# A change to a kernel

A Trainium2 kernel in Tile for eight cores. Each change is traced through the code before it is run; then its result is given, and at the end why.

## The kernel

This version passes the check below.

~~~python
import numpy as np
import ml_dtypes
import concourse.bass as bass
import concourse.tile as tile
from concourse import mybir
F32 = mybir.dt.float32
BF = mybir.dt.bfloat16
ET = mybir.EngineType
MAN = {ET.PE, ET.DVE, ET.Activation, ET.SP}
U32 = mybir.dt.uint32
ALU = mybir.AluOpType
ACT = mybir.ActivationFunctionType
AX = mybir.AxisListType
NB = 16
GB = 8
NG = 2
W = 46
S = 47
K = 16
C = 64
D = 128
L = 750
TW = GB * W
TS = GB * S
NJ = 16
STARTS = [max(0, 48 * j - 8) for j in range(15)] + [L - 64]
HB = GB // 2
HW = HB * W
P4 = TS // 4
def input_shard_spec():
    return {"x": (("core_a", "core_b", "hbm"), None, None)}
def _consts():
    bf = ml_dtypes.bfloat16
    ident = np.eye(128, dtype=np.float32)
    cen = ident - 1.0 / 128
    ones = np.ones((128, 1), np.float32) / 128
    msk = np.zeros((128, 8), np.float32)
    for b in range(8):
        msk[b * 16:(b + 1) * 16, b] = 1
    iota = np.tile(np.arange(8, dtype=np.float32)[None], (128, 1))
    perm = np.zeros((128, 48), np.float32)
    for kp in range(16):
        k = 2 * (kp % 8) + kp // 8
        perm[2 * k + 1, kp] = 1
        perm[2 * k, 32 + kp] = 1
    c = np.concatenate([ident, cen, ones, ones, msk, iota, perm], axis=1).astype(bf)
    sel = np.zeros((66, 16, 64), np.float32)
    p = np.arange(64)
    for kp in range(16):
        par, kk = kp // 8, kp % 8
        k = 2 * kk + par
        sel[kp, kp] = 1
        sel[32 + kp, kp] = 1
        sel[64, kp] = 1
        sel[65, kp] = k - p
    base = np.zeros((2, GB, W), np.float32)
    for w in range(W):
        base[0, :, w] = 16 * w - STARTS[w // 3]
    base[1] = 1
    pos = np.arange(S, dtype=np.float32)[:, None]
    div = np.exp(np.arange(0, D, 2, dtype=np.float32) * np.float32(-np.log(10000.0) / D))
    pe = np.zeros((S, D), np.float32)
    pe[:, 0::2] = np.sin(pos * div)
    pe[:, 1::2] = np.cos(pos * div)
    return c, sel.reshape(66, -1).astype(bf), base.reshape(2, -1).astype(bf), np.ascontiguousarray(pe.T)
def kernel(tc, ins, outs):
    nc = tc.nc
    x = ins["x"]
    out = outs[0]
    c_np, sel_np, base_np, pe_np = _consts()
    c_dr = nc.inline_tensor(c_np, "k_consts")
    sel_dr = nc.inline_tensor(sel_np, "k_sel")
    base_dr = nc.inline_tensor(base_np, "k_base")
    pe_dr = nc.inline_tensor(pe_np, "k_pe")
    with (
        tc.tile_pool(name="const", bufs=1) as cp,
        tc.tile_pool(name="work", bufs=2) as wp,
        tc.tile_pool(name="psA", bufs=4, space=bass.MemoryType.PSUM) as psA,
        tc.tile_pool(name="psB", bufs=4, space=bass.MemoryType.PSUM) as psB,
        tc.tile_pool(name="dram", bufs=2, space=bass.MemoryType.DRAM) as dp,
    ):
        pools = (psA, psB)
        def ps(shape, dt=F32, g=1):
            return pools[g].tile(shape, dt, tag="g", name="psg")
        xw, xb, R = [], [], []
        for g in range(NG):
            xw.append(cp.tile([W, GB, K * C], BF, name=f"xw{g}"))
            xb.append(cp.tile([128, HB, NJ, C], BF, name=f"xb{g}"))
            R.append(cp.tile([66, TW], BF, name=f"R{g}"))
        def load_xw(g):
            for h in range(2):
                b0 = g * GB + h * HB
                nc.sync.dma_start(
                    xw[g][:, h * HB:(h + 1) * HB, :],
                    x[b0:b0 + HB, 0:W * K, :].rearrange("b (w k) c -> w b (k c)", k=K))
        def load_xb(g):
            x0 = x[0:1, 0:1, :]
            for b in range(HB):
                for h in range(2):
                    bb = g * GB + h * HB + b
                    nc.sync.dma_start(
                        xb[g][h * 64:(h + 1) * 64, b, 1:15, :],
                        bass.AP(x0.tensor, bb * L * C + STARTS[1] * C, [[C, 64], [48 * C, 14], [1, C]]))
            for j in (0, 15):
                for h in range(2):
                    b0 = g * GB + h * HB
                    (nc.scalar if g == 0 else nc.sync).dma_start(
                        xb[g][h * 64:(h + 1) * 64, :, j, :],
                        x[b0:b0 + HB, STARTS[j]:STARTS[j] + 64, :].rearrange("b p c -> p b c"))
        warm = cp.tile([128, 512], BF)
        nc.vector.memset(warm[:], 0.0)
        for i in range(9):
            pw = ps([128, 512])
            nc.tensor.matmul(pw[:], lhsT=warm[:, 0:128], rhs=warm[:], start=True, stop=True)
        def fill(ap, reps):
            sh = list(ap.shape)
            n = 1
            for v in sh[1:]:
                n *= v
            rhs = warm[:, 0:n]
            if len(sh) == 3:
                rhs = rhs.rearrange("p (a b) -> p a b", a=sh[1])
            for _ in range(reps):
                nc.tensor.matmul(ap, lhsT=warm[:, 0:sh[0]], rhs=rhs, start=True, stop=True)
        load_xw(0)
        cst = cp.tile([128, 322], BF)
        nc.scalar.dma_start(cst[:], c_dr[:, :])
        ident = cst[:, 0:128]
        cen = cst[:, 128:256]
        ones1 = cst[:, 256:257]
        msk8 = cst[:, 258:266]
        iota8 = cst[:, 266:274]
        perm = cst[0:32, 274:322]
        wo = cp.tile([32, C * K], BF)
        nc.scalar.dma_start(wo[:], ins["L0_tok_w_off"].rearrange("o c k -> o (c k)"))
        boffr = cp.tile([32, 1], BF)
        nc.gpsimd.dma_start(boffr[:], ins["L0_tok_b_off"].rearrange("(o f) -> o f", f=1))
        sel = cp.tile([66, 16, 64], BF)
        nc.scalar.dma_start(sel[:], sel_dr[:, :].rearrange("p (k l) -> p k l", k=16))
        for g in range(NG):
            nc.vector.memset(R[g][0:64, :], 0.0)
            nc.gpsimd.dma_start(R[g][64:66, :], base_dr[:, :])
        wot = cp.tile([128, 8, 128], BF)
        nc.vector.memset(wot[:], 0.0)
        load_xb(0)
        load_xw(1)
        wd = cp.tile([128, C * K], BF)
        nc.gpsimd.dma_start(wd[:], ins["L0_tok_w_def"].rearrange("o c k -> o (c k)"))
        wqkv = cp.tile([128, 3, 128], BF)
        for i, n in enumerate(("Wq", "Wk", "Wv")):
            nc.gpsimd.dma_start(wqkv[:, i, :], ins["L0_attn_" + n][:, :])
        w1a = cp.tile([16, 256], BF)
        nc.gpsimd.dma_start(w1a[:], ins["L0_attn_W1"][:, :])
        pe_t = cp.tile([128, S], F32)
        nc.gpsimd.dma_start(pe_t[:], pe_dr[:, :])
        misc = cp.tile([13, 128], BF)
        nc.gpsimd.dma_start(misc[0:8, :], ins["L0_ffn_b1"][:, :])
        nc.gpsimd.dma_start(misc[8:9, :], ins["L0_ffn_sb1"].rearrange("(o f) -> o f", o=1))
        nc.gpsimd.dma_start(misc[9:10, :], ins["L0_tok_b_def"].rearrange("(o f) -> o f", o=1))
        nc.gpsimd.dma_start(misc[10:11, :], ins["L0_tok_cls_token"].rearrange("a o f -> (a o) f"))
        nc.gpsimd.dma_start(
            misc[11:12, :].rearrange("o (b h) -> o b h", h=16),
            ins["L0_attn_b1"].rearrange("(o f) -> o f", o=1).unsqueeze(1).broadcast_to([1, 8, 16]))
        nc.gpsimd.dma_start(
            misc[12:13, :].rearrange("o (b h) -> o b h", h=16),
            ins["L0_attn_W2"][:, :].unsqueeze(1).broadcast_to([1, 8, 16]))
        gwr = cp.tile([8, 128], BF)
        nc.gpsimd.dma_start(gwr[:], ins["L0_ffn_gate_w"][:, :])
        b2a = cp.tile([128, 128], BF)
        nc.gpsimd.memset(b2a[:], 0.0)
        nc.gpsimd.dma_start(b2a[0:8, :], ins["L0_ffn_b2"][:, :])
        nc.gpsimd.dma_start(b2a[32:33, :], ins["L0_ffn_sb2"].rearrange("(o f) -> o f", o=1))
        mhalf = cp.tile([128, 4], F32)
        nc.gpsimd.memset(mhalf[:], -0.5)
        w1 = cp.tile([128, 9, 128], BF)
        w2 = cp.tile([128, 9, 128], BF)
        cts = []
        for g in range(NG):
            ct = cp.tile([128, TS], BF, name=f"ct{g}")
            nc.gpsimd.memset(ct[:], 0.0)
            nc.gpsimd.memset(ct[32:33, :], 1.0)
            cts.append(ct)
        def load_ffn():
            nc.sync.dma_start(w1[:, 0:8, :], ins["L0_ffn_w1"].rearrange("e h f -> h e f"))
            nc.sync.dma_start(w1[:, 8, :], ins["L0_ffn_sw1"][:, :])
            nc.sync.dma_start(w2[:, 0:8, :], ins["L0_ffn_w2"].rearrange("e h f -> h e f"))
            nc.sync.dma_start(w2[:, 8, :], ins["L0_ffn_sw2"][:, :])
        boff = cp.tile([48, 1], F32)
        pt = ps([48, 1])
        nc.tensor.matmul(pt[:], lhsT=perm, rhs=boffr[:], start=True, stop=True)
        nc.vector.tensor_copy(boff[:], pt[:])
        wor = cp.tile([32, 8, 128], BF)
        nc.vector.tensor_copy(
            wor[:].rearrange("o kk (par c) -> o kk par c", par=2),
            wo[:].rearrange("o (c kk par) -> o kk par c", par=2, c=C))
        pt = ps([128, 8, 32], BF)
        for kk in range(8):
            nc.tensor.transpose(pt[:, kk, :], wor[:, kk, :], ident[0:32, 0:32])
        ptv = pt[:].rearrange("p kk (k q t) -> p kk q k t", q=2, t=2)
        for t in range(2):
            o0 = 0 if t == 1 else 32
            nc.vector.tensor_copy(
                wot[:, :, o0:o0 + 16].rearrange("p kk (q k) -> p kk q k", q=2), ptv[:, :, :, :, t])
        st = [dict(), dict()]
        def s_xpose(g):
            d = st[g]
            xT = d["xT"] = wp.tile([128, GB, 8, W], BF, tag="xT", name="xT")
            for b2 in range(GB // 2):
                pt = ps([128, 2, 8, W], BF, g)
                for i in range(2):
                    for kk in range(8):
                        nc.tensor.transpose(
                            pt[:, i, kk, :], xw[g][:, b2 * 2 + i, kk * 128:(kk + 1) * 128], ident[0:W, 0:W])
                if b2 % 2 == 0:
                    nc.scalar.copy(xT[:, b2 * 2:b2 * 2 + 2], pt[:])
                else:
                    nc.vector.tensor_copy(xT[:, b2 * 2:b2 * 2 + 2], pt[:])
                yield
        def s_off(g):
            d = st[g]
            xT = d["xT"]
            po = ps([128, GB, W], F32, g)
            fill(po[:], 5 if g == 0 else 3)
            for kk in range(8):
                nc.tensor.matmul(po[:], lhsT=wot[:, kk, :], rhs=xT[:, :, kk, :], start=(kk == 0), stop=(kk == 7))
            pof = po[:].rearrange("p b w -> p (b w)")
            r = R[g]
            ady = wp.tile([48, TW], F32, tag="ady", name="ady")
            nc.scalar.activation(ady[32:48, :], pof[32:48, :], ACT.Abs, bias=boff[32:48, :])
            nc.vector.tensor_scalar(r[0:16, :], pof[0:16, :], boff[0:16, :], None, op0=ALU.add)
            wyn = wp.tile([48, TW], BF, tag="wyn", name="wyn")
            nc.vector.tensor_scalar(wyn[32:48, :], ady[32:48, :], 1.0, 1.0, op0=ALU.min, op1=ALU.subtract)
            nc.vector.scalar_tensor_tensor(
                r[32:48, :], in0=pof[0:16, :], scalar=boff[0:16, :], in1=r[0:16, :], op0=ALU.add, op1=ALU.subtract)
            wyd = dp.tile([16, TW], BF, tag="wyd", name="wyd")
            nc.sync.dma_start(wyd[:], wyn[32:48, :])
            wyb = d["wyb"] = wp.tile([128, 8, TW], BF, tag="wyb", name="wyb")
            for par in range(2):
                nc.sync.dma_start(
                    wyb[par * 64:(par + 1) * 64],
                    wyd[par * 8:par * 8 + 8, :].unsqueeze(0).broadcast_to([64, 8, TW]))
            yield
        def s_hat(g):
            d = st[g]
            r = R[g]
            H = d["H"] = wp.tile([128, 16, HW], BF, tag="H", name="H")
            for k2 in range(8):
                pd = ps([128, 2, HW], F32, g)
                if k2 == 0:
                    fill(pd[:], 6 if g == 0 else 1)
                for i in range(2):
                    for h in range(2):
                        nc.tensor.matmul(
                            pd[h * 64:(h + 1) * 64, i, :], lhsT=sel[:, k2 * 2 + i, :],
                            rhs=r[:, h * HW:(h + 1) * HW], start=True, stop=True)
                ab = wp.tile([128, 2, HW], BF, tag="ab", name="ab", bufs=4)
                nc.scalar.activation(ab[:], pd[:], ACT.Abs)
                nc.vector.tensor_scalar(
                    H[:, k2 * 2:k2 * 2 + 2, :], ab[:], 1.0, 1.0, op0=ALU.min, op1=ALU.subtract)
                yield
        def s_interp(g):
            d = st[g]
            H, wyb = d["H"], d["wyb"]
            val = d["val"] = wp.tile([128, GB, 8, W], BF, tag="val", name="val")
            for b in range(HB):
                pv = [ps([128, 8, W], F32, g) for _ in range(2)]
                for j in range(NJ):
                    w0 = 3 * j
                    n = min(3, W - w0)
                    for h in range(2):
                        for par in range(2):
                            nc.tensor.matmul(
                                pv[h][par * 64:(par + 1) * 64, :, w0:w0 + n], lhsT=xb[g][h * 64:(h + 1) * 64, b, j, :],
                                rhs=H[h * 64:(h + 1) * 64, par * 8:par * 8 + 8, b * W + w0:b * W + w0 + n],
                                start=True, stop=True)
                for h in range(2):
                    bb = h * HB + b
                    nc.vector.tensor_tensor(val[:, bb], pv[h][:], wyb[:, :, bb * W:(bb + 1) * W], op=ALU.mult)
                yield
        def s_conv(g):
            d = st[g]
            val = d["val"]
            pc = ps([128, GB, W], F32, g)
            fill(pc[:], 2)
            for kk in range(8):
                nc.tensor.matmul(pc[:], lhsT=wdt[:, kk, :], rhs=val[:, :, kk, :], start=(kk == 0), stop=(kk == 7))
            h = d["h"] = wp.tile([128, GB, S], BF, tag="h", name="h")
            nc.gpsimd.tensor_copy(h[:, :, 0:1], clsc[:].unsqueeze(1).broadcast_to([128, GB, 1]))
            nc.vector.tensor_tensor(
                h[:, :, 1:S], pc[:], posb[:, 1:S].unsqueeze(1).broadcast_to([128, GB, W]), op=ALU.add)
            yield
        def s_ln(g, key):
            d = st[g]
            hf = d[key][:].rearrange("p b s -> p (b s)")
            pc = ps([128, TS], F32, g)
            fill(pc[:], 2)
            nc.tensor.matmul(pc[:], lhsT=cen, rhs=hf, start=True, stop=True)
            sq = wp.tile([128, TS], BF, tag="sq", name="sq")
            nc.scalar.activation(sq[:], pc[:], ACT.Square)
            xc = wp.tile([128, TS], BF, tag="xc", name="xc")
            nc.scalar.copy(xc[:], pc[:])
            yield
            pb = ps([128, TS], F32, g)
            fill(pb[:], 2)
            pvr = ps([P4, 4], F32, g)
            for j in range(4):
                nc.tensor.matmul(pvr[:, j:j + 1], lhsT=sq[:, j * P4:(j + 1) * P4], rhs=ones1, start=True, stop=True)
            ve = wp.tile([P4, 4], F32, tag="ve", name="ve")
            nc.vector.tensor_scalar(ve[:], pvr[:], 1e-5, None, op0=ALU.add)
            rs = wp.tile([P4, 4], BF, tag="rs", name="rs")
            nc.gpsimd.tensor_tensor(rs[:], ve[:], mhalf[0:P4, :], op=ALU.pow)
            yield
            fill(pb[:], 3)
            for j in range(4):
                nc.tensor.matmul(
                    pb[:, j * P4:(j + 1) * P4], lhsT=rs[:, j:j + 1].broadcast_to([P4, 128]),
                    rhs=ident[0:P4, 0:P4], start=True, stop=True)
            xn = d["xn"] = wp.tile([128, TS], BF, tag="xn", name="xn")
            nc.vector.tensor_tensor(xn[:], pb[:], xc[:], op=ALU.mult)
            yield
        def s_pre(g):
            d = st[g]
            xn = d["xn"]
            phq = ps([128, 2, 64], F32, g)
            for i in range(2):
                for b in range(GB):
                    nc.tensor.matmul(
                        phq[:, i, 0:S], lhsT=ublk[i][:, b * 128:(b + 1) * 128],
                        rhs=xn[:, b * S:(b + 1) * S], start=(b == 0), stop=(b == GB - 1))
            hqk = wp.tile([128, 2, S], BF, tag="hqk", name="hqk")
            nc.vector.tensor_copy(hqk[:, 0, :], phq[:, 0, 0:S])
            nc.vector.tensor_scalar(hqk[:, 1, :], phq[:, 1, 0:S], mcol[:, 11:12], None, op0=ALU.add)
            yield
            pp = ps([128, TS], F32, g)
            nc.tensor.matmul(pp[:], lhsT=amat[:], rhs=xn[:], start=True, stop=True)
            pT = wp.tile([128, TS], BF, tag="pT", name="pT")
            nc.scalar.copy(pT[:], pp[:])
            yield
            hid = wp.tile([128, S, S], BF, tag="hid", name="hid")
            pS = d["pS"] = ps([S, S, GB], F32, g)
            def est(ka, kb):
                for k in range(ka, kb):
                    nc.tensor.matmul(
                        pS[:, k, :], lhsT=hid[:, k, :], rhs=w2blk[:], start=False, stop=True, skip_group_check=True)
            for ci, k0 in enumerate(range(0, S, 10)):
                n = min(10, S - k0)
                pp2 = ps([128, 10, S], F32, g)
                nc.tensor.matmul(
                    pp2[:, 0:n, :], lhsT=ident, rhs=hqk[:, 0:1, :].broadcast_to([128, n, S]), start=True, stop=False)
                nc.tensor.matmul(
                    pp2[:, 0:n, :], lhsT=ident, rhs=hqk[:, 1, k0:k0 + n].unsqueeze(2).broadcast_to([128, n, S]),
                    start=False, stop=True)
                nc.scalar.activation(hid[:, k0:k0 + n, :], pp2[:, 0:n, :], ACT.Tanh)
                if ci == 1:
                    for b in range(GB):
                        nc.tensor.matmul(
                            pS[:, :, b], lhsT=pT[:, b * S:(b + 1) * S], rhs=xn[:, b * S:(b + 1) * S], start=(b == 0),
                            stop=False, skip_group_check=True)
                yield
                if ci >= 2:
                    est(k0 - 20, k0 - 10)
            est(30, 40)
            vsb = d["vsb"] = wp.tile([S, GB, 128], BF, tag="vsb", name="vsb")
            for q in range(2):
                pvv = ps([S, 4, 128], F32, g)
                for i in range(4):
                    b = q * 4 + i
                    nc.tensor.matmul(pvv[:, i, :], lhsT=xn[:, b * S:(b + 1) * S], rhs=wvt[:], start=True, stop=True)
                if q == 0:
                    est(40, 47)
                nc.scalar.copy(vsb[:, q * 4:q * 4 + 4, :], pvv[:])
            yield
        def s_soft(g):
            d = st[g]
            pS, vsb, h = d["pS"], d["vsb"], d["h"]
            pSv = pS[:].rearrange("q k b -> q b k")
            mx = wp.tile([S, GB], BF, tag="mx", name="mx")
            nc.vector.tensor_reduce(mx[:], pSv, axis=AX.X, op=ALU.max, negate=True)
            nc.tensor.matmul(
                pS[:], lhsT=ident[0:S, 0:S], rhs=mx[:].unsqueeze(1).broadcast_to([S, S, GB]), start=False, stop=True,
                skip_group_check=True)
            sd = wp.tile([S, GB, S], BF, tag="sd", name="sd")
            nc.scalar.activation(sd[:], pSv, ACT.Exp)
            yield
            sm = wp.tile([S, GB], F32, tag="sm", name="sm")
            nc.vector.tensor_reduce(sm[:], sd[:], axis=AX.X, op=ALU.add)
            rc = wp.tile([S, GB], F32, tag="rc", name="rc")
            nc.vector.reciprocal(rc[:], sm[:])
            at = wp.tile([S, GB, S], BF, tag="at", name="at")
            nc.vector.tensor_tensor(at[:], sd[:], rc[:].unsqueeze(2).broadcast_to([S, GB, S]), op=ALU.mult)
            yield
            pT2 = ps([S, GB, 64], BF, g)
            for b in range(GB):
                nc.tensor.transpose(pT2[:, b, 0:S], at[:, b, :], ident[0:S, 0:S])
            att = wp.tile([S, GB, S], BF, tag="att", name="att")
            nc.vector.tensor_copy(att[:], pT2[:, :, 0:S])
            yield
            pav = ps([128, GB, S], F32, g)
            for b in range(GB):
                nc.tensor.matmul(pav[:, b, :], lhsT=vsb[:, b, :], rhs=att[:, b, :], start=True, stop=True)
            h2 = d["h2"] = wp.tile([128, GB, S], BF, tag="h2", name="h2")
            nc.vector.tensor_tensor(h2[:], pav[:], h[:], op=ALU.add)
            yield
        def s_gate(g):
            d = st[g]
            xn = d["xn"]
            ct = cts[g]
            xnv = xn[:].rearrange("p (t j) -> p j t", j=4)
            pg = ps([P4, 4, 8], F32, g)
            for j in range(4):
                nc.tensor.matmul(pg[:, j, :], lhsT=xnv[:, j, :], rhs=gwt[:], start=True, stop=True)
            lg = wp.tile([P4, 4, 8], F32, tag="lg", name="lg")
            nc.vector.tensor_copy(lg[:], pg[:])
            yield
            m8 = wp.tile([P4, 4, 8], F32, tag="m8", name="m8")
            i8 = wp.tile([P4, 4, 8], U32, tag="i8", name="i8")
            for j in range(4):
                nc.vector.max(m8[:, j, :], lg[:, j, :])
            dl = wp.tile([P4, 4, 8], F32, tag="dl", name="dl")
            nc.vector.tensor_tensor(dl[:], lg[:], m8[:, :, 0:1].broadcast_to([P4, 4, 8]), op=ALU.subtract)
            ex = wp.tile([P4, 4, 8], F32, tag="ex", name="ex")
            nc.scalar.activation(ex[:], dl[:], ACT.Exp)
            for j in range(4):
                nc.vector.max_index(i8[:, j, :], m8[:, j, :], lg[:, j, :])
            yield
            if8 = wp.tile([P4, 4, 2], F32, tag="if8", name="if8")
            nc.vector.tensor_copy(if8[:], i8[:, :, 0:2])
            mk = wp.tile([P4, 4, 2, 8], F32, tag="mk", name="mk")
            nc.vector.tensor_tensor(
                mk[:], iota8[0:P4].unsqueeze(1).unsqueeze(1).broadcast_to([P4, 4, 2, 8]),
                if8[:].unsqueeze(3).broadcast_to([P4, 4, 2, 8]), op=ALU.is_equal)
            mks = wp.tile([P4, 4, 8], F32, tag="mks", name="mks")
            nc.vector.tensor_tensor(mks[:], mk[:, :, 0, :], mk[:, :, 1, :], op=ALU.add)
            yield
            em = wp.tile([P4, 4, 8], F32, tag="em", name="em")
            nc.vector.tensor_tensor(em[:], ex[:], mks[:], op=ALU.mult)
            sm = wp.tile([P4, 4], F32, tag="gsm", name="gsm")
            nc.vector.tensor_reduce(sm[:], em[:], axis=AX.X, op=ALU.add)
            nc.vector.tensor_scalar(sm[:], sm[:], 1e-20, None, op0=ALU.add)
            rc = wp.tile([P4, 4], F32, tag="grc", name="grc")
            nc.vector.reciprocal(rc[:], sm[:])
            cb = wp.tile([P4, 4, 8], BF, tag="cb", name="cb")
            nc.vector.tensor_tensor(cb[:], em[:], rc[:].unsqueeze(2).broadcast_to([P4, 4, 8]), op=ALU.mult)
            yield
            pct = ps([8, 4, 128], BF, g)
            for j in range(4):
                nc.tensor.transpose(pct[:, j, 0:P4], cb[:, j, :], ident[0:P4, 0:P4])
            nc.vector.tensor_copy(ct[0:8, :].rearrange("e (t j) -> e j t", j=4), pct[:, :, 0:P4])
            yield
        def s_moe(g):
            d = st[g]
            xn, h2 = d["xn"], d["h2"]
            ct = cts[g]
            h1 = wp.tile([128, 9, TS], BF, tag="h1", name="h1")
            py = ps([P4, 4, 128], F32, g)
            order = (8, 0, 1, 2, 3, 4, 5, 6, 7)
            def yacc(lv, rhs, start=False, stop=False):
                v = lv.rearrange("p (t j) -> p j t", j=4)
                for j in range(4):
                    nc.tensor.matmul(
                        py[:, j, :], lhsT=v[:, j, :], rhs=rhs, start=start and j == 0, stop=stop,
                        skip_group_check=True)
            done = []
            for e in order:
                pz = ps([128, TS], F32, g)
                nc.tensor.matmul(pz[:], lhsT=w1[:, e, :], rhs=xn[:], start=True, stop=True)
                nc.scalar.activation(h1[:, e, :], pz[:], ACT.Relu, bias=mcol[:, e:e + 1])
                if e < 8:
                    pcb = ps([128, TS], F32, 0)
                    nc.tensor.matmul(
                        pcb[:], lhsT=ident[:, e:e + 1].broadcast_to([128, 128]), rhs=ct[:], start=True, stop=True)
                    cbe = pcb[:]
                    nc.vector.tensor_tensor(h1[:, e, :], h1[:, e, :], cbe, op=ALU.mult)
                if e == 8:
                    yacc(h2[:].rearrange("p b s -> p (b s)"), ident, start=True)
                    yacc(ct[:], b2a[:])
                done.append(e)
                if len(done) > 2:
                    yacc(h1[:, done[-3], :], w2[:, done[-3], :])
                yield
            tail = done[-2:]
            for e in tail:
                yacc(h1[:, e, :], w2[:, e, :], stop=(e == 7))
                yield
            o = d["o"] = wp.tile([P4, 4, 128], BF, tag="o", name="o")
            nc.vector.tensor_copy(o[:, 0:2], py[:, 0:2])
            nc.scalar.copy(o[:, 2:4], py[:, 2:4])
            yield
        outv = out.rearrange("(r g b) s d -> g r (b s d)", r=8, g=NG)
        def s_send(g):
            o = st[g]["o"]
            every = cp.tile([P4, 8, 512], BF, name=f"every{g}")
            with tc.collective(replica_groups=[list(range(8))], shared_outs=[every[:]], sems=1) as cc:
                (recv,) = cc.sems
                inc = cc.remote_dma_broadcast_einops(
                    every[:], o[:].rearrange("p j d -> p (j d)"), remote_sem=recv, repeat="R p f -> S p R f")
                cc.wait_inc(recv, inc, acquire=[every[:]])
            nc.sync.dma_start(outv[g].rearrange("r (p f) -> p r f", p=P4), every[:])
            yield
        def chain(*gens):
            for gen in gens:
                yield from gen
        def run(gen):
            for _ in gen:
                pass
        def mix(*gens):
            live = list(gens)
            while live:
                for q in list(live):
                    if next(q, live) is live:
                        live.remove(q)
        with tc.manual_schedule(engines=MAN):
            run(s_xpose(0))
            wdt = cp.tile([128, 8, 128], BF)
            wdr = cp.tile([128, 8, 128], BF)
            nc.vector.tensor_copy(
                wdr[:].rearrange("o kk (par c) -> o kk par c", par=2),
                wd[:].rearrange("o (c kk par) -> o kk par c", par=2, c=C))
            run(s_off(0))
            run(s_hat(0))
            pt = ps([128, 8, 128], BF)
            for kk in range(8):
                nc.tensor.transpose(pt[:, kk, :], wdr[:, kk, :], ident)
            nc.vector.tensor_copy(wdt[:], pt[:])
            pt = ps([128, 13], BF)
            nc.tensor.transpose(pt[:], misc[:], ident[0:13, 0:13])
            mcol = cp.tile([128, 13], F32)
            nc.vector.tensor_copy(mcol[:], pt[:])
            posb = cp.tile([128, S], F32)
            nc.vector.tensor_scalar(posb[:], pe_t[:], mcol[:, 9:10], None, op0=ALU.add)
            clsc = cp.tile([128, 1], F32)
            nc.vector.tensor_scalar(clsc[:], pe_t[:, 0:1], mcol[:, 10:11], None, op0=ALU.add)
            w2blk = cp.tile([128, 8], BF)
            nc.vector.tensor_scalar(w2blk[:], msk8, mcol[:, 12:13], None, op0=ALU.mult)
            pa = ps([128, 128])
            nc.tensor.matmul(pa[:], lhsT=wqkv[:, 0, :], rhs=wqkv[:, 1, :], start=True, stop=True)
            amat = cp.tile([128, 128], BF)
            nc.scalar.activation(amat[:], pa[:], ACT.Copy, scale=float(D) ** -0.5)
            pt = ps([128, 128], BF)
            nc.tensor.transpose(pt[:], wqkv[:, 2, :], ident)
            wvt = cp.tile([128, 128], BF)
            nc.vector.tensor_copy(wvt[:], pt[:])
            pt = ps([128, 2, 16], BF)
            for i in range(2):
                nc.tensor.transpose(pt[:, i, :], w1a[:, i * 128:(i + 1) * 128], ident[0:16, 0:16])
            w1t = cp.tile([128, 2, 16], BF)
            nc.vector.tensor_copy(w1t[:], pt[:])
            ublk = []
            for i in range(2):
                pu = ps([128, 16])
                nc.tensor.matmul(pu[:], lhsT=wqkv[:, i, :], rhs=w1t[:, i, :], start=True, stop=True)
                ub = cp.tile([128, 8 * 144], BF, name=f"ublk{i}")
                nc.vector.memset(ub[:], 0.0)
                nc.vector.tensor_copy(
                    ub[:].rearrange("p (b f) -> p b f", f=144)[:, :, 0:16],
                    pu[:].unsqueeze(1).broadcast_to([128, 8, 16]))
                ublk.append(ub)
            pt = ps([128, 8], BF)
            nc.tensor.transpose(pt[:], gwr[:], ident[0:8, 0:8])
            gwt = cp.tile([128, 8], BF)
            nc.vector.tensor_copy(gwt[:], pt[:])
            run(s_xpose(1))
            load_xb(1)
            run(s_off(1))
            load_ffn()
            mix(s_interp(0), s_hat(1))
            run(s_conv(0))
            mix(s_ln(0, "h"), s_interp(1))
            run(s_conv(1))
            mix(s_pre(0), s_ln(1, "h"))
            mix(chain(s_soft(0), s_ln(0, "h2")), s_pre(1))
            mix(chain(s_gate(0)), chain(s_soft(1)))
            mix(chain(s_moe(0)), chain(s_ln(1, "h2"), s_gate(1)))
            run(s_send(0))
            run(s_moe(1))
            run(s_send(1))
~~~

## The check

Each version is built for the chip and then run in the instruction-level simulator with its race detector on. The run must end, and the outputs must be finite and agree with the reference within bounds. A version can fail by a data race, a semaphore race, a deadlock, NaN or inf, wrong values, a read of memory that it has not written, or a refusal by the build. The simulator fills memory that was never written with NaN and refuses most reads of bytes that still belong to an earlier tile. Tile gives a tile its slot at its first write; tiles of one tag take their slots in the order in which the code first writes them, while other ready work may be reordered; a deadlock over slots is found when the kernel is built. The race detector takes semaphore waits and drains, with what follows from them, as order. Queue order serves between TensorE's matmuls and transposes, except in the row-tile case below; on another engine it does not order a compute instruction's write after an earlier compute instruction's read, whatever the distance. It also counts as data races, when nothing orders them, two engines on one PSUM bank and 32-partition quadrant, reads included; two matmuls from different row tiles of one tiling mode into one bank and quadrant; and two Pool instructions in which different Q7 cores both read or both write the same 16 partitions, the cores being counted from each operand's start partition. A wait on an engine's compute instruction covers its earlier compute instructions. Most reads of SBUF or PSUM bytes last written under another tensor's name are refused, padding included.

## Change 1, to the kernel above

~~~diff
--- before.py
+++ after.py
@@ -43,7 +43,6 @@
         k = 2 * (kp % 8) + kp // 8
         perm[2 * k + 1, kp] = 1
         perm[2 * k, 32 + kp] = 1
-    c = np.concatenate([ident, cen, ones, ones, msk, iota, perm], axis=1).astype(bf)
     sel = np.zeros((66, 16, 64), np.float32)
     p = np.arange(64)
     for kp in range(16):
@@ -62,16 +61,18 @@
     pe = np.zeros((S, D), np.float32)
     pe[:, 0::2] = np.sin(pos * div)
     pe[:, 1::2] = np.cos(pos * div)
-    return c, sel.reshape(66, -1).astype(bf), base.reshape(2, -1).astype(bf), np.ascontiguousarray(pe.T)
+    c = np.concatenate([ident, cen, ones, ones, msk, iota, perm], axis=1).astype(bf)
+    pet = np.ascontiguousarray(pe.T).astype(np.float32).view(bf)
+    c = np.ascontiguousarray(np.concatenate([c, pet], axis=1)).view(np.float32)
+    return c, sel.reshape(66, -1).astype(bf), np.concatenate([base.reshape(2, -1)] * 2, axis=1).astype(bf)
 def kernel(tc, ins, outs):
     nc = tc.nc
     x = ins["x"]
     out = outs[0]
-    c_np, sel_np, base_np, pe_np = _consts()
+    c_np, sel_np, base_np = _consts()
     c_dr = nc.inline_tensor(c_np, "k_consts")
     sel_dr = nc.inline_tensor(sel_np, "k_sel")
     base_dr = nc.inline_tensor(base_np, "k_base")
-    pe_dr = nc.inline_tensor(pe_np, "k_pe")
     with (
         tc.tile_pool(name="const", bufs=1) as cp,
         tc.tile_pool(name="work", bufs=2) as wp,
@@ -82,11 +83,12 @@
         pools = (psA, psB)
         def ps(shape, dt=F32, g=1):
             return pools[g].tile(shape, dt, tag="g", name="psg")
-        xw, xb, R = [], [], []
+        xw, xb = [], []
+        Rt = cp.tile([66, NG, TW], BF, name="Rt")
+        R = [Rt[:, 0, :], Rt[:, 1, :]]
         for g in range(NG):
             xw.append(cp.tile([W, GB, K * C], BF, name=f"xw{g}"))
             xb.append(cp.tile([128, HB, NJ, C], BF, name=f"xb{g}"))
-            R.append(cp.tile([66, TW], BF, name=f"R{g}"))
         def load_xw(g):
             for h in range(2):
                 b0 = g * GB + h * HB
@@ -104,7 +106,7 @@
             for j in (0, 15):
                 for h in range(2):
                     b0 = g * GB + h * HB
-                    (nc.scalar if g == 0 else nc.sync).dma_start(
+                    nc.sync.dma_start(
                         xb[g][h * 64:(h + 1) * 64, :, j, :],
                         x[b0:b0 + HB, STARTS[j]:STARTS[j] + 64, :].rearrange("b p c -> p b c"))
         warm = cp.tile([128, 512], BF)
@@ -123,36 +125,34 @@
             for _ in range(reps):
                 nc.tensor.matmul(ap, lhsT=warm[:, 0:sh[0]], rhs=rhs, start=True, stop=True)
         load_xw(0)
-        cst = cp.tile([128, 322], BF)
-        nc.scalar.dma_start(cst[:], c_dr[:, :])
+        cstf = cp.tile([128, 161 + S], F32)
+        nc.scalar.dma_start(cstf[:], c_dr[:, :])
+        cst = cstf[:].bitcast(BF)
         ident = cst[:, 0:128]
         cen = cst[:, 128:256]
         ones1 = cst[:, 256:257]
         msk8 = cst[:, 258:266]
         iota8 = cst[:, 266:274]
         perm = cst[0:32, 274:322]
+        pe_t = cstf[:, 161:161 + S]
         wo = cp.tile([32, C * K], BF)
         nc.scalar.dma_start(wo[:], ins["L0_tok_w_off"].rearrange("o c k -> o (c k)"))
         boffr = cp.tile([32, 1], BF)
         nc.gpsimd.dma_start(boffr[:], ins["L0_tok_b_off"].rearrange("(o f) -> o f", f=1))
         sel = cp.tile([66, 16, 64], BF)
         nc.scalar.dma_start(sel[:], sel_dr[:, :].rearrange("p (k l) -> p k l", k=16))
-        for g in range(NG):
-            nc.vector.memset(R[g][0:64, :], 0.0)
-            nc.gpsimd.dma_start(R[g][64:66, :], base_dr[:, :])
+        nc.vector.memset(Rt[0:64], 0.0)
+        nc.gpsimd.dma_start(Rt[64:66], base_dr[:, :].rearrange("p (g n) -> p g n", g=NG))
         wot = cp.tile([128, 8, 128], BF)
         nc.vector.memset(wot[:], 0.0)
-        load_xb(0)
-        load_xw(1)
         wd = cp.tile([128, C * K], BF)
-        nc.gpsimd.dma_start(wd[:], ins["L0_tok_w_def"].rearrange("o c k -> o (c k)"))
+        nc.scalar.dma_start(wd[:], ins["L0_tok_w_def"].rearrange("o c k -> o (c k)"))
         wqkv = cp.tile([128, 3, 128], BF)
         for i, n in enumerate(("Wq", "Wk", "Wv")):
-            nc.gpsimd.dma_start(wqkv[:, i, :], ins["L0_attn_" + n][:, :])
+            nc.scalar.dma_start(wqkv[:, i, :], ins["L0_attn_" + n][:, :])
+        load_xb(0)
         w1a = cp.tile([16, 256], BF)
         nc.gpsimd.dma_start(w1a[:], ins["L0_attn_W1"][:, :])
-        pe_t = cp.tile([128, S], F32)
-        nc.gpsimd.dma_start(pe_t[:], pe_dr[:, :])
         misc = cp.tile([13, 128], BF)
         nc.gpsimd.dma_start(misc[0:8, :], ins["L0_ffn_b1"][:, :])
         nc.gpsimd.dma_start(misc[8:9, :], ins["L0_ffn_sb1"].rearrange("(o f) -> o f", o=1))
@@ -172,6 +172,11 @@
         nc.gpsimd.dma_start(b2a[32:33, :], ins["L0_ffn_sb2"].rearrange("(o f) -> o f", o=1))
         mhalf = cp.tile([128, 4], F32)
         nc.gpsimd.memset(mhalf[:], -0.5)
+        ublk = []
+        for i in range(2):
+            ub = cp.tile([128, 8 * 144], BF, name=f"ublk{i}")
+            nc.vector.memset(ub[:], 0.0)
+            ublk.append(ub)
         w1 = cp.tile([128, 9, 128], BF)
         w2 = cp.tile([128, 9, 128], BF)
         cts = []
@@ -234,6 +239,8 @@
                 r[32:48, :], in0=pof[0:16, :], scalar=boff[0:16, :], in1=r[0:16, :], op0=ALU.add, op1=ALU.subtract)
             wyd = dp.tile([16, TW], BF, tag="wyd", name="wyd")
             nc.sync.dma_start(wyd[:], wyn[32:48, :])
+            if g == 0:
+                load_xw(1)
             wyb = d["wyb"] = wp.tile([128, 8, TW], BF, tag="wyb", name="wyb")
             for par in range(2):
                 nc.sync.dma_start(
@@ -342,15 +349,24 @@
                 for k in range(ka, kb):
                     nc.tensor.matmul(
                         pS[:, k, :], lhsT=hid[:, k, :], rhs=w2blk[:], start=False, stop=True, skip_group_check=True)
+            pre = wp.tile([128, 17, S], BF, tag="pre", name="pre")
+            for kk in ((30, 40), (40, 47)):
+                n = kk[1] - kk[0]
+                nc.gpsimd.tensor_tensor(
+                    pre[:, kk[0] - 30:kk[1] - 30, :], hqk[:, 0:1, :].broadcast_to([128, n, S]),
+                    hqk[:, 1, kk[0]:kk[1]].unsqueeze(2).broadcast_to([128, n, S]), op=ALU.add)
             for ci, k0 in enumerate(range(0, S, 10)):
                 n = min(10, S - k0)
-                pp2 = ps([128, 10, S], F32, g)
-                nc.tensor.matmul(
-                    pp2[:, 0:n, :], lhsT=ident, rhs=hqk[:, 0:1, :].broadcast_to([128, n, S]), start=True, stop=False)
-                nc.tensor.matmul(
-                    pp2[:, 0:n, :], lhsT=ident, rhs=hqk[:, 1, k0:k0 + n].unsqueeze(2).broadcast_to([128, n, S]),
-                    start=False, stop=True)
-                nc.scalar.activation(hid[:, k0:k0 + n, :], pp2[:, 0:n, :], ACT.Tanh)
+                if k0 < 30:
+                    pp2 = ps([128, 10, S], F32, g)
+                    nc.tensor.matmul(
+                        pp2[:, 0:n, :], lhsT=ident, rhs=hqk[:, 0:1, :].broadcast_to([128, n, S]), start=True, stop=False)
+                    nc.tensor.matmul(
+                        pp2[:, 0:n, :], lhsT=ident, rhs=hqk[:, 1, k0:k0 + n].unsqueeze(2).broadcast_to([128, n, S]),
+                        start=False, stop=True)
+                    nc.scalar.activation(hid[:, k0:k0 + n, :], pp2[:, 0:n, :], ACT.Tanh)
+                else:
+                    nc.scalar.activation(hid[:, k0:k0 + n, :], pre[:, k0 - 30:k0 - 30 + n, :], ACT.Tanh)
                 if ci == 1:
                     for b in range(GB):
                         nc.tensor.matmul(
@@ -423,12 +439,11 @@
             for j in range(4):
                 nc.vector.max_index(i8[:, j, :], m8[:, j, :], lg[:, j, :])
             yield
-            if8 = wp.tile([P4, 4, 2], F32, tag="if8", name="if8")
-            nc.vector.tensor_copy(if8[:], i8[:, :, 0:2])
+            if8 = i8[:, :, 0:2]
             mk = wp.tile([P4, 4, 2, 8], F32, tag="mk", name="mk")
             nc.vector.tensor_tensor(
                 mk[:], iota8[0:P4].unsqueeze(1).unsqueeze(1).broadcast_to([P4, 4, 2, 8]),
-                if8[:].unsqueeze(3).broadcast_to([P4, 4, 2, 8]), op=ALU.is_equal)
+                if8.unsqueeze(3).broadcast_to([P4, 4, 2, 8]), op=ALU.is_equal)
             mks = wp.tile([P4, 4, 8], F32, tag="mks", name="mks")
             nc.vector.tensor_tensor(mks[:], mk[:, :, 0, :], mk[:, :, 1, :], op=ALU.add)
             yield
@@ -447,45 +462,73 @@
                 nc.tensor.transpose(pct[:, j, 0:P4], cb[:, j, :], ident[0:P4, 0:P4])
             nc.vector.tensor_copy(ct[0:8, :].rearrange("e (t j) -> e j t", j=4), pct[:, :, 0:P4])
             yield
-        def s_moe(g):
-            d = st[g]
-            xn, h2 = d["xn"], d["h2"]
+        def yacc(d, lv, rhs, start=False, stop=False):
+            v = lv.rearrange("p (t j) -> p j t", j=4)
+            for j in range(4):
+                nc.tensor.matmul(
+                    d["py"][:, j, :], lhsT=v[:, j, :], rhs=rhs, start=start and j == 0, stop=stop,
+                    skip_group_check=True)
+        def s_moez(g, e, h1):
+            pz = ps([128, TS], F32, g)
+            nc.tensor.matmul(pz[:], lhsT=w1[:, e, :], rhs=st[g]["xn"][:], start=True, stop=True)
+            nc.scalar.activation(h1[:, e, :], pz[:], ACT.Relu, bias=mcol[:, e:e + 1])
+        def s_out(g):
+            d = st[g]
+            py = d["py"]
+            o = d["o"] = wp.tile([P4, 4, 128], BF, tag="o", name="o")
+            nc.vector.tensor_copy(o[:, 0:2], py[:, 0:2])
+            nc.scalar.copy(o[:, 2:4], py[:, 2:4])
+            yield
+        ORDER = (8, 0, 1, 2, 3, 4, 5, 6, 7)
+        def s_moe_bc(g):
+            d = st[g]
+            ct = cts[g]
+            cd = dp.tile([8, TS], BF, tag="cd", name="cd")
+            cB = d["cB"] = wp.tile([128, 8, TS], BF, tag="cB", name="cB", bufs=1)
+            nc.sync.dma_start(cd[:], ct[0:8, :])
+            nc.sync.dma_start(cB[:], cd[:].unsqueeze(0).broadcast_to([128, 8, TS]))
+            yield
+        def s_moe1(g):
+            d = st[g]
+            h1 = d["h1"] = wp.tile([128, 9, TS], BF, tag="h1", name="h1")
+            for e in ORDER:
+                s_moez(g, e, h1)
+                yield
+        def s_moe2(g):
+            d = st[g]
+            h1, cB = d["h1"], d["cB"]
+            d["py"] = ps([P4, 4, 128], F32, g)
+            yacc(d, d["h2"][:].rearrange("p b s -> p (b s)"), ident, start=True)
+            yacc(d, cts[g][:], b2a[:])
+            yacc(d, h1[:, 8, :], w2[:, 8, :])
+            yield
+            for e in range(8):
+                nc.vector.tensor_tensor(h1[:, e, :], h1[:, e, :], cB[:, e, :], op=ALU.mult)
+                yacc(d, h1[:, e, :], w2[:, e, :], stop=(e == 7))
+                yield
+        def s_moe_t(g):
+            d = st[g]
             ct = cts[g]
             h1 = wp.tile([128, 9, TS], BF, tag="h1", name="h1")
-            py = ps([P4, 4, 128], F32, g)
-            order = (8, 0, 1, 2, 3, 4, 5, 6, 7)
-            def yacc(lv, rhs, start=False, stop=False):
-                v = lv.rearrange("p (t j) -> p j t", j=4)
-                for j in range(4):
-                    nc.tensor.matmul(
-                        py[:, j, :], lhsT=v[:, j, :], rhs=rhs, start=start and j == 0, stop=stop,
-                        skip_group_check=True)
+            d["py"] = ps([P4, 4, 128], F32, g)
             done = []
-            for e in order:
-                pz = ps([128, TS], F32, g)
-                nc.tensor.matmul(pz[:], lhsT=w1[:, e, :], rhs=xn[:], start=True, stop=True)
-                nc.scalar.activation(h1[:, e, :], pz[:], ACT.Relu, bias=mcol[:, e:e + 1])
+            for e in ORDER:
+                s_moez(g, e, h1)
                 if e < 8:
                     pcb = ps([128, TS], F32, 0)
                     nc.tensor.matmul(
                         pcb[:], lhsT=ident[:, e:e + 1].broadcast_to([128, 128]), rhs=ct[:], start=True, stop=True)
-                    cbe = pcb[:]
-                    nc.vector.tensor_tensor(h1[:, e, :], h1[:, e, :], cbe, op=ALU.mult)
+                    nc.vector.tensor_tensor(h1[:, e, :], h1[:, e, :], pcb[:], op=ALU.mult)
                 if e == 8:
-                    yacc(h2[:].rearrange("p b s -> p (b s)"), ident, start=True)
-                    yacc(ct[:], b2a[:])
+                    yacc(d, d["h2"][:].rearrange("p b s -> p (b s)"), ident, start=True)
+                    yacc(d, ct[:], b2a[:])
                 done.append(e)
                 if len(done) > 2:
-                    yacc(h1[:, done[-3], :], w2[:, done[-3], :])
-                yield
-            tail = done[-2:]
-            for e in tail:
-                yacc(h1[:, e, :], w2[:, e, :], stop=(e == 7))
-                yield
-            o = d["o"] = wp.tile([P4, 4, 128], BF, tag="o", name="o")
-            nc.vector.tensor_copy(o[:, 0:2], py[:, 0:2])
-            nc.scalar.copy(o[:, 2:4], py[:, 2:4])
-            yield
+                    yacc(d, h1[:, done[-3], :], w2[:, done[-3], :])
+                yield
+            for e in done[-2:]:
+                yacc(d, h1[:, e, :], w2[:, e, :], stop=(e == 7))
+                yield
         outv = out.rearrange("(r g b) s d -> g r (b s d)", r=8, g=NG)
         def s_send(g):
             o = st[g]["o"]
@@ -527,7 +570,7 @@
             mcol = cp.tile([128, 13], F32)
             nc.vector.tensor_copy(mcol[:], pt[:])
             posb = cp.tile([128, S], F32)
-            nc.vector.tensor_scalar(posb[:], pe_t[:], mcol[:, 9:10], None, op0=ALU.add)
+            nc.vector.tensor_scalar(posb[:], pe_t, mcol[:, 9:10], None, op0=ALU.add)
             clsc = cp.tile([128, 1], F32)
             nc.vector.tensor_scalar(clsc[:], pe_t[:, 0:1], mcol[:, 10:11], None, op0=ALU.add)
             w2blk = cp.tile([128, 8], BF)
@@ -545,16 +588,12 @@
                 nc.tensor.transpose(pt[:, i, :], w1a[:, i * 128:(i + 1) * 128], ident[0:16, 0:16])
             w1t = cp.tile([128, 2, 16], BF)
             nc.vector.tensor_copy(w1t[:], pt[:])
-            ublk = []
             for i in range(2):
                 pu = ps([128, 16])
                 nc.tensor.matmul(pu[:], lhsT=wqkv[:, i, :], rhs=w1t[:, i, :], start=True, stop=True)
-                ub = cp.tile([128, 8 * 144], BF, name=f"ublk{i}")
-                nc.vector.memset(ub[:], 0.0)
                 nc.vector.tensor_copy(
-                    ub[:].rearrange("p (b f) -> p b f", f=144)[:, :, 0:16],
+                    ublk[i][:].rearrange("p (b f) -> p b f", f=144)[:, :, 0:16],
                     pu[:].unsqueeze(1).broadcast_to([128, 8, 16]))
-                ublk.append(ub)
             pt = ps([128, 8], BF)
             nc.tensor.transpose(pt[:], gwr[:], ident[0:8, 0:8])
             gwt = cp.tile([128, 8], BF)
@@ -566,11 +605,14 @@
             mix(s_interp(0), s_hat(1))
             run(s_conv(0))
             mix(s_ln(0, "h"), s_interp(1))
-            run(s_conv(1))
-            mix(s_pre(0), s_ln(1, "h"))
+            mix(s_pre(0), chain(s_conv(1), s_ln(1, "h")))
             mix(chain(s_soft(0), s_ln(0, "h2")), s_pre(1))
-            mix(chain(s_gate(0)), chain(s_soft(1)))
-            mix(chain(s_moe(0)), chain(s_ln(1, "h2"), s_gate(1)))
+            mix(s_gate(0), s_soft(1))
+            run(s_moe_bc(0))
+            mix(s_moe1(0), s_ln(1, "h2"))
+            mix(s_moe2(0), s_gate(1))
+            run(s_out(0))
             run(s_send(0))
-            run(s_moe(1))
+            run(s_moe_t(1))
+            run(s_out(1))
             run(s_send(1))
~~~

### Trace

1. Hunks in the diff's order.
- `_consts`: `c` becomes an fp32 view with `pe.T` appended; `base` is doubled along axis 1.
- `Rt` [66,2,368] replaces two R tiles.
- xb columns j=0 and 15 go to `nc.sync`.
- `cstf` is loaded as F32; `cst` is its bitcast and `pe_t` a slice.
- One memset and one DMA fill `Rt`.
- `wd` and `wqkv` move to `nc.scalar`; `load_xw(1)` moves into `s_off(0)`.
- The `ublk` memsets move earlier.
- `pre`: Pool adds replace the `pp2` matmuls for k0 = 30 and 40.
- `if8` becomes a U32 slice of `i8`.
- The MoE is split: group 0 uses a DRAM-broadcast `cB` and two passes, group 1 the old form.
- The final schedule changes: `s_conv(1)` is mixed with `s_pre(0)`.

2. Constants. The widths 128+128+1+1+8+8+48 give 322 bf16 columns. `pet` is 47 fp32 = 94 bf16 columns. The total is 416 bf16 = 208 fp32 = 161 + S, the shape of `cstf`. Column 322 is byte 644 = 161·4, so `cstf[:, 161:161 + S]` is exactly `pe.T`. Source and tile are both F32, so the scalar-queue DMA does not cast. Do the fp32 words read as NaN? The high halves are 0, 1, -1/128, 127/128, 1/128 or 0..7, or true sines, so no exponent is all ones. The bitcast is a view of one tile, so the bytes keep its name.

3. `Rt`. Rows 0–63 are written by `nc.vector.memset(Rt[0:64], 0.0)`, rows 64–65 by the DMA from [2,736] viewed as [2,2,368]. Columns 0–367 and 368–735 both hold the old base. `s_hat` reads `r[:, h * HW:(h + 1) * HW]` over all 66 rows, and every row has a writer under the name Rt. `s_off(1)` writes `Rt[:,1]` only. If the tracker were coarse, it would only add a wait on earlier PE reads, which are earlier in code as well.

4. Moved DMAs. Does `wd` on the scalar queue cast? The Trainium skill says that a casting DMA must be issued from GpSimd. `wo` on `nc.scalar` and w1 and w2 on `nc.sync` load other weights into BF tiles in the passing code, so those inputs are bf16. The declared dtypes of `L0_tok_w_def` and Wq are not printed; they are the same family of weights. `load_xw(1)` is issued on SP in `s_off(0)`, between `wyd` and `wyb`; the first reader of xw[1] is `run(s_xpose(1))`, later in code. SP waits there on `wyn`, from DVE, and on earlier DMAs, so no cycle arises.

5. `ublk`. Each tile is memset once, then columns `[:, :, 0:16]` are copied at stride 144: 8·144 = 1152 covers it. Block b starts at 128b, so its data sits at columns 16b of lhsT block b. The list exists before `s_pre` reads it.

6. `pre`. Shape is [128,17,47]; the chunks write 0:10 and 10:17, and reads are at k0-30 = 0 (n=10) and 10 (n=7). Inputs `hqk` and output are SBUF, legal for Pool, which may not touch PSUM. Both instructions start at partition 0 with 128 rows, so each core keeps its own 16 partitions. `hqk` comes from DVE before and ACT reads after, all through Tile dependencies. There are only two `pre` tiles for two slots, so no slot is reused. Can ACT's fixed order block? ACT at ci=3 waits for Pool, Pool for DVE's `hqk`, DVE for `phq`; none of these waits for a later ACT instruction. Rounding the sum to bf16 before Tanh adds a relative error of about 2^-9 to a hidden layer that is already bf16: small.

7. PSUM in `s_pre(0)`, pool psA, 4 slots. First writes run phq, pp, pp2(0), pp2(1), pS, pp2(2), pvv, pvv. pS holds one; each other is released by a copy or Tanh earlier in the stream. `s_conv(1)` and `s_ln(1)` use psB only: pc; then pc, pb, pvr. At most three are live. `d["h"]` is set by `s_conv(1)` before `s_ln(1, "h")` starts in the chain. The est calls still cover 0–10, 10–20, 20–30, 30–40 and 40–47 after their Tanh.

8. Gate. `i8[:, :, 0:2]` is U32 with strides 8,1, then 0 for the broadcast: three free dims. The Trainium skill states that VectorE converts integer operands to fp32, exact below 2^24; indices are 0–7. Equality against bf16 iota 0–7 holds.

9. MoE group 0. `cd` [8,376] is written whole from `ct[0:8, :]` on SP, then read broadcast into `cB`; the one queue does not order this write and the read after it, but the DRAM tile carries the dependency, as for `wyd`. `s_moe1` writes all nine h1 blocks (8, then 0..7) through psA `pz`, each released by its Relu. `s_moe2` takes `py` [94,4,128] fp32, 2048 bytes, one bank. Only j=0 of the h2 term has start; the other column ranges find clear bits and overwrite. Then e=0: DVE multiplies h1[:,0] by cB[:,0], then four matmuls; e=7 has stop. The terms are h2, bias, shared expert and eight experts, each once, as before. `s_gate(1)` writes cts[1] in between, not cts[0].

10. Slots of xn: (0,h), (1,h), (0,h2), (1,h2). The fourth needs the slot of (1,h), whose last reader is `s_pre(1)`, before `mix(s_moe1(0), s_ln(1, "h2"))`. `st[0]["xn"]` stays the third. h1 has two tiles for two slots. `s_moe_t(1)` puts pcb in psA after `s_out(0)` has read py; `s_out(1)` finds the new `d["py"]`.

11. Space, padded to 32 bytes. The const pool is about 97,024 bytes, including xw 32,768, xb 16,384 and every 16,384. The work tiles sum to 50,208 a slot, 100,416 for two, plus ab 2,944 and cB 6,016. The total is 206,400, against about 208 KiB: about 6.3 KiB is left.

12. Weighing. No certain fault was met. The riskiest new access is ACT's read of `pre`, closed by Tile's dependency on the two Pool adds that write all 17 rows; next come the bitcast constants, closed by the byte count 644, and the undisclosed dtype of the moved weights. The forecast is that the version passes.

Verdict before the run: it passes the check (chance of passing: 84 in 100).

### Result

The version passed the check.

## Why change 1 passed

A near version produced NaN or inf:

~~~text
concourse.bass_interp.WorkerFailure: Worker process crashed during simulation: 1 (exit code 1), 3 (exit code 1), 4 (exit code 1), 6 (exit code 1), 7 (exit code 1), 8 (exit code 1)
Worker 1 raised bass_rust.NonfiniteError: k_consts has 244 nan elements, 0.4582331730769231%
(The other workers' errors are in this exception's `raised`, and on stderr.)
~~~

From that version to this one:

~~~diff
--- before.py
+++ after.py
@@ -64,5 +64,5 @@
     c = np.concatenate([ident, cen, ones, ones, msk, iota, perm], axis=1).astype(bf)
     pet = np.ascontiguousarray(pe.T).astype(np.float32).view(bf)
-    c = np.concatenate([c, pet], axis=1)
+    c = np.ascontiguousarray(np.concatenate([c, pet], axis=1)).view(np.float32)
     return c, sel.reshape(66, -1).astype(bf), np.concatenate([base.reshape(2, -1)] * 2, axis=1).astype(bf)
 def kernel(tc, ins, outs):
@@ -126,6 +126,7 @@
                 nc.tensor.matmul(ap, lhsT=warm[:, 0:sh[0]], rhs=rhs, start=True, stop=True)
         load_xw(0)
-        cst = cp.tile([128, 322 + 2 * S], BF)
-        nc.scalar.dma_start(cst[:], c_dr[:, :])
+        cstf = cp.tile([128, 161 + S], F32)
+        nc.scalar.dma_start(cstf[:], c_dr[:, :])
+        cst = cstf[:].bitcast(BF)
         ident = cst[:, 0:128]
         cen = cst[:, 128:256]
@@ -134,5 +135,5 @@
         iota8 = cst[:, 266:274]
         perm = cst[0:32, 274:322]
-        pe_t = cst[:, 322:322 + 2 * S].bitcast(F32)
+        pe_t = cstf[:, 161:161 + S]
         wo = cp.tile([32, C * K], BF)
         nc.scalar.dma_start(wo[:], ins["L0_tok_w_off"].rearrange("o c k -> o (c k)"))
@@ -452,6 +453,8 @@
             nc.vector.tensor_reduce(sm[:], em[:], axis=AX.X, op=ALU.add)
             nc.vector.tensor_scalar(sm[:], sm[:], 1e-20, None, op0=ALU.add)
+            rc = wp.tile([P4, 4], F32, tag="grc", name="grc")
+            nc.vector.reciprocal(rc[:], sm[:])
             cb = wp.tile([P4, 4, 8], BF, tag="cb", name="cb")
-            nc.vector.tensor_tensor(cb[:], em[:], sm[:].unsqueeze(2).broadcast_to([P4, 4, 8]), op=ALU.divide)
+            nc.vector.tensor_tensor(cb[:], em[:], rc[:].unsqueeze(2).broadcast_to([P4, 4, 8]), op=ALU.mult)
             yield
             pct = ps([8, 4, 128], BF, g)
~~~

The change packs `pe.T` beside the bf16 constants in one DRAM tensor, `k_consts`, and that packing could most easily have broken. In the near version the tensor stayed bf16, so each fp32 value of `pet` was stored as two bf16 elements. A low half is only mantissa bits; where, read as bf16, its exponent field comes out all ones and its fraction is not zero, the checker sees NaN. The message counts "244 nan elements, 0.4582331730769231%": 244 of 128·416 = 53,248 elements, the whole tensor.

This version ends with `.view(np.float32)` and loads `cstf`, an F32 tile of 161 + 47 = 208 columns. The sine and cosine words are then read as the finite numbers they are. Each other word takes its exponent from its odd bf16 column, whose value is 0, ±1/128, 127/128, 1, 3, 5 or 7, so it is finite too. `cst = cstf[:].bitcast(BF)` is used only in columns 0 to 321 and `pe_t` starts at byte 161·4 = 644 = 322·2, so no used bf16 slice covers a sine's low half.

The deciding rule is that the source which a DMA reads is tested for NaN in the dtype of the view through which it is read; the near version's DMA read `c_dr[:, :]` as bf16, with no bitcast, which agrees with the message. The bytes are the same in both versions and a non-casting DMA copies them unchanged, so by the code a chip would likely get the right constants either way (not run). The last hunk, which replaces the gate's `ALU.divide` by a reciprocal and a multiply, does not touch `k_consts`, and the message says nothing of it.

The trace in hindsight. The forecast was right. Step 2 decided it: it asked whether the fp32 words read as NaN, and closed that with the high halves and with byte 644 as the start of `pe_t`. The space total of step 11 recounts to 97,024 + 100,416 + 2,944 + 6,016 = 206,400 bytes, and about 208 KiB leaves about 6,400. Step 4 rested on unprinted dtypes for `L0_tok_w_def` and the attention weights; the pass settles that the build takes those loads on `nc.scalar`. It also settles that the bf16 sum in `pre` stays within the bounds.

To carry over. When constants of two dtypes are packed into one tensor, check that every element read is finite in the dtype of the view through which each DMA or instruction reads it, and that each bitcast slice starts at the byte where its own data begins.
